# A change to a kernel

A Trainium2 kernel in Tile for eight cores. Each change is traced through the code before it is run; then its result is given, and at the end why.

## The inputs

From the reference program:

~~~python
kernel_name = 'mk_cond_seq_d1_seqx_r4_8a4a62'
~~~

The reference program's inputs, by name, type and shape, before any split over the cores:

~~~text
x: bfloat16 [16, 256, 256]
cond_1024: bfloat16 [16, 256]
L0_cond_adaln_mamba_w: bfloat16 [256, 768]
L0_cond_adaln_mamba_b: bfloat16 [768]
L0_cond_adaln_mlp_w: bfloat16 [256, 768]
L0_cond_adaln_mlp_b: bfloat16 [768]
L0_cond_mlp_w1: bfloat16 [256, 512]
L0_cond_mlp_w2: bfloat16 [256, 512]
L0_cond_mlp_w3: bfloat16 [512, 256]
L0_cond_fwd_in_w: bfloat16 [256, 1024]
L0_cond_fwd_xproj_w: bfloat16 [512, 640]
L0_cond_fwd_dt_bias: bfloat16 [512]
L0_cond_fwd_A_log: bfloat16 [512, 64]
L0_cond_fwd_D: bfloat16 [512]
L0_cond_fwd_out_w: bfloat16 [512, 256]
L0_cond_bwd_in_w: bfloat16 [256, 1024]
L0_cond_bwd_xproj_w: bfloat16 [512, 640]
L0_cond_bwd_dt_bias: bfloat16 [512]
L0_cond_bwd_A_log: bfloat16 [512, 64]
L0_cond_bwd_D: bfloat16 [512]
L0_cond_bwd_out_w: bfloat16 [512, 256]
~~~

## The kernel

This version passes the check below.

~~~python
from concourse import mybir
BF = mybir.dt.bfloat16
F32 = mybir.dt.float32
ALU = mybir.AluOpType
ACTF = mybir.ActivationFunctionType
ENG = mybir.EngineType
EPS = 1e-5
PRE = "L0_cond_"
DIRS = ("fwd", "bwd")
T = 512
L = 256
TC = 8
def input_shard_spec():
    ax = ("core_a", "core_b", "hbm")
    return {"x": (ax, None, None), "cond_1024": (ax, None)}
def kernel(tc, ins, outs):
    nc = tc.nc
    W = {k[len(PRE):]: v[:] for k, v in ins.items() if k.startswith(PRE)}
    x, cond, out = ins["x"][:], ins["cond_1024"][:], outs[0][:]
    with tc.sbuf_pool(name="const", bufs=1) as cp:
        IJ = cp.tile([128, 3, 128], BF, name="IJ")
        M32 = cp.tile([128, 32], BF, name="M32")
        M64 = cp.tile([128, 64], BF, name="M64")
        ones = cp.tile([1, 128], BF, name="ones")
        nc.gpsimd.memset(IJ[:], 0.0)
        def diag(ap, n, base, step):
            nc.gpsimd.affine_select(out=ap, in_=ap, pattern=[[step, n]], compare_op=ALU.not_equal, fill=1.0, base=base, channel_multiplier=1)
        diag(IJ[:, 0, :], 128, 0, -1)
        diag(IJ[:, 1, 0:64], 64, -63, 1)
        diag(IJ[:, 1, 64:128], 64, -127, 1)
        diag(IJ[:, 2, 64:128], 64, 0, -1)
        diag(IJ[:, 2, 0:64], 64, -64, -1)
        nc.gpsimd.memset(M32[:], 0.0)
        for l in range(4):
            diag(M32[:], 32, -32 * l, -1)
        nc.gpsimd.memset(M64[:], 0.0)
        for l in range(2):
            diag(M64[:], 64, -64 * l, -1)
        nc.gpsimd.memset(ones[:], 1.0)
        mhalf = cp.tile([128, 4], F32, name="mhalf")
        nc.gpsimd.memset(mhalf[:], -0.5)
        xt = cp.tile([128, 4, 256], BF, name="xt")
        ow, dD = {}, {}
        xs, sz, dtX, Ut, Ax, dcb, yg, ysb, CT, bc = {}, {}, {}, {}, {}, {}, {}, {}, {}, {}
        for d in DIRS:
            xs[d] = cp.tile([128, 4, T], BF, name=f"xs_{d}")
            sz[d] = cp.tile([128, 4, T], BF, name=f"sz_{d}")
            dtX[d] = cp.tile([128, 8, L], BF, name=f"dtX_{d}")
            Ut[d] = cp.tile([128, 4, 512], BF, name=f"Ut_{d}")
            Ax[d] = cp.tile([128, 2, 8, 64], BF, name=f"Ax_{d}")
            dcb[d] = cp.tile([128, 4, 64], BF, name=f"dcb_{d}")
            CT[d] = cp.tile([128, L], BF, name=f"CT_{d}")
            bc[d] = cp.tile([128, 4, 128], BF, name=f"bc_{d}")
            ysb[d] = cp.tile([128, 4, 512], BF, name=f"ysb_{d}")
            dD[d] = cp.tile([128, 4, 128], BF, name=f"dD_{d}")
            ow[d] = cp.tile([128, 4, 256], BF, name=f"ow_{d}")
        g1 = cp.tile([128, 256], F32, name="g1")
        g2 = cp.tile([128, 256], F32, name="g2")
        m2 = cp.tile([128, 4, 2], F32, name="m2")
        def layernorm(pool, src, name):
            st = pool.tile([128, 4, 6], F32, name=f"st_{name}")
            mv = pool.tile([128, 4, 2], F32, name=f"mv_{name}")
            rs = pool.tile([128, 4], F32, name=f"rs_{name}")
            xn = pool.tile([128, 4, 256], BF, name=f"xn_{name}")
            for k in range(4):
                nc.vector.bn_stats(out=st[:, k, :], in_=src[:, k, :])
                nc.vector.bn_aggr(out=mv[:, k, :], in_=st[:, k, :])
            nc.vector.tensor_scalar(out=rs[:], in0=mv[:, :, 1], scalar1=EPS, scalar2=None, op0=ALU.add)
            nc.gpsimd.tensor_tensor(out=rs[:], in0=rs[:], in1=mhalf[:], op=ALU.pow)
            for k in range(4):
                nc.vector.tensor_scalar(out=xn[:, k, :], in0=src[:, k, :], scalar1=mv[:, k, 0:1], scalar2=rs[:, k:k + 1], op0=ALU.subtract, op1=ALU.mult)
            return xn
        CH = [1, 2, 2, 2, 4, 4, 4, 4] + [TC] * 29
        CT0 = [1 + sum(CH[:c]) for c in range(len(CH))]
        CHUNK = [0] + [c for c, n in enumerate(CH) for _ in range(n)]
        GN = [min(8, 16 // n) for n in CH]
        NB = [32 // g for g in GN]
        END = [sum(NB[:c + 1]) for c in range(len(CH))]
        ORDER = [(c, f, g0, r) for c, n in enumerate(CH) for f in range(2) for g0 in range(0, 8, GN[c]) for r in range(2)]
        Bx, E, A, Y, H, TMP, Cx = {}, {}, {}, {}, {}, {}, {}
        with (
            tc.sbuf_pool(name="early", bufs=1) as ep,
            tc.psum_pool(name="psA", bufs=2) as psA,
            tc.manual_schedule(engines={ENG.PE, ENG.DVE, ENG.Activation, ENG.Pool}),
        ):
            emitted = 0
            def make_B(d, tb, h, lo, hi, eng):
                if lo == 0:
                    Bx[d, tb, h] = ep.tile([128, 32, 64], BF, name=f"Bx_{d}", bufs=2)
                n = hi - lo
                eng.tensor_tensor(out=Bx[d, tb, h][:, lo:hi], in0=bc[d][:, tb, 0:64].unsqueeze(1).to_broadcast([128, n, 64]), in1=M64[:, 32 * h + lo:32 * h + hi].unsqueeze(2).to_broadcast([128, n, 64]), op=ALU.mult)
            def put_C(d, tb, h):
                view = Cx[d, h][:].rearrange("p (t s) -> p t s", s=65)[:, :, 32 * h]
                t0 = tb * 64 + h * 32
                nc.gpsimd.tensor_copy(out=view, in_=CT[d][:, t0:t0 + 32])
            def make_E(d, c, eng):
                e = E[d, c] = ep.tile([128, 8, TC, 32], BF, name=f"E_{d}", bufs=2)
                n, t0 = CH[c], CT0[c]
                eng.tensor_tensor(out=e[:, :, 0:n], in0=dtX[d][:, :, t0:t0 + n].unsqueeze(3).to_broadcast([128, 8, n, 32]), in1=M32[:].unsqueeze(1).unsqueeze(1).to_broadcast([128, 8, n, 32]), op=ALU.mult)
            def bank():
                nonlocal emitted
                if emitted >= len(ORDER):
                    return
                c, f, g0, r = ORDER[emitted]
                emitted += 1
                d, n = DIRS[f], CH[c]
                G = GN[c]
                if g0 == 0 and r == 0:
                    A[d, c] = ep.tile([128, TC, 512], BF, name=f"A_{d}", bufs=3)
                ag = psA.tile([128, 512], F32, name="arg")
                R = slice(r * 64, r * 64 + 64)
                for g in range(G):
                    for b in range(2):
                        nc.tensor.matmul(ag[b * 64:b * 64 + 64, g * 32 * n:(g + 1) * 32 * n], lhsT=Ax[d][R, b, g0 + g, :], rhs=E[d, c][R, g0 + g, 0:n].rearrange("p t e -> p (t e)"), start=True, stop=True)
                o = A[d, c][:, 0:n].rearrange("p t (g r e) -> p g t r e", g=8, r=2)[:, g0:g0 + G, :, r, :]
                nc.scalar.activation(out=o, in_=ag[:, 0:G * n * 32].rearrange("p (g t e) -> p g t e", g=G, t=n), func=ACTF.Exp, scale=-1.0)
                if g0 + G == 8 and r == 1 and c + 2 < len(CH):
                    make_E(d, c + 2, nc.gpsimd)
            adw, inx, inz, xpw, alog, dtb, Dk, adT, adr, hT, dtbf = {}, {}, {}, {}, {}, {}, {}, {}, {}, {}, {}
            for s in ("mamba", "mlp"):
                adw[s] = ep.tile([128, 2, 768], BF, name=f"adw_{s}")
                adT[s] = ep.tile([128, 4], BF, name=f"adT_{s}")
                adr[s] = ep.tile([1, 256], BF, name=f"adr_{s}")
            for d in DIRS:
                inz[d] = ep.tile([128, 2, 512], BF, name=f"inz_{d}")
                xpw[d] = ep.tile([128, 4, 640], BF, name=f"xpw_{d}")
                hT[d] = ep.tile([128, 2, 4, 2, 64], BF, name=f"hT_{d}")
                Dk[d] = ep.tile([128, 4], BF, name=f"Dk_{d}")
            cT = ep.tile([128, 2, 2], BF, name="cT")
            cB = ep.tile([128, 2, 2, 64], BF, name="cB")
            S = ep.tile([128, 2, 2, 128], BF, name="S")
            u, dt = sz, ysb
            def modvec(ps, s, m):
                for c in range(4):
                    o = ps[:, 2 * c:2 * c + 2]
                    for k in range(2):
                        nc.tensor.matmul(o, lhsT=adw[s][:, k, c * 128:(c + 1) * 128], rhs=cT[:, k, :], start=(k == 0), stop=(k == 1))
                pv = ps[:, 0:8].rearrange("p (c b) -> p c b", c=4)
                nc.vector.tensor_tensor(out=m[:], in0=pv, in1=adT[s][:].unsqueeze(2).to_broadcast([128, 4, 2]), op=ALU.add)
                nc.vector.tensor_scalar(out=m[:, 2:4, :], in0=m[:, 2:4, :], scalar1=1.0, scalar2=None, op0=ALU.add)
            def gate(s, g):
                ps = psA.tile([128, 512], F32, name="arg")
                for k in range(2):
                    nc.tensor.matmul(ps[:, :256], lhsT=cB[:, k].rearrange("p b i -> p (b i)"), rhs=adw[s][:, k, 512:768], start=(k == 0), stop=False)
                nc.tensor.matmul(ps[:, :256], lhsT=ones[:], rhs=adr[s][:], start=False, stop=True)
                nc.scalar.activation(out=g[:], in_=ps[:, :256], func=ACTF.Copy)
            def zproj(d, m):
                ps = psA.tile([128, 512], F32, name="arg")
                for k in range(2):
                    nc.tensor.matmul(ps[:], lhsT=inz[d][:, k, m * 128:(m + 1) * 128], rhs=hT[d][:, k].rearrange("p a b t -> p (a b t)"), start=(k == 0), stop=(k == 1))
                nc.scalar.activation(out=sz[d][:, m, :], in_=ps[:], func=ACTF.Copy)
            def permute_rest(d, dg):
                ps = psA.tile([128, 512], F32, name="arg")
                tok = dt[d][:, dg, :].rearrange("p (k b i) -> p k b i", k=4, b=2)
                for jj in range(2):
                    for b in range(2):
                        nc.tensor.matmul(ps[:, jj * 192:(jj + 1) * 192], lhsT=S[:, jj, b, :], rhs=tok[:, 1:4, 1 - b, :], start=(b == 0), stop=(b == 1))
                nc.scalar.activation(out=dtX[d][:, 2 * dg:2 * dg + 2, 64:256], in_=ps[:, 0:384].rearrange("p (g t) -> p g t", g=2), func=ACTF.Copy)
            def c_state(ps, d, lo, hi):
                n = (hi - lo) * 64
                for b in range(2):
                    for k in range(4):
                        nc.tensor.matmul(ps[b * 64:(b + 1) * 64, 0:n], lhsT=xpw[d][:, k, 576:640], rhs=xs[d][:, k, :].rearrange("p (k b i) -> p k b i", k=4, b=2)[:, lo:hi, 1 - b, :], start=(k == 0), stop=(k == 3))
                return CT[d][:, lo * 64:hi * 64], ps[:, 0:n]
            def c_rest(d):
                o, i_ = c_state(psA.tile([128, 512], F32, name="arg"), d, 1, 4)
                nc.scalar.activation(out=o, in_=i_, func=ACTF.Copy)
            def u_tok(ps, d, tb):
                for m in range(4):
                    nc.tensor.matmul(ps[:, m * 128:(m + 1) * 128], lhsT=u[d][:, m, tb * 128:(tb + 1) * 128], rhs=IJ[:, 0, :], start=True, stop=True)
            def u_rest(d, tb):
                ps = psA.tile([128, 512], F32, name="arg")
                u_tok(ps, d, tb)
                nc.scalar.activation(out=Ut[d][:, tb, :], in_=ps[:], func=ACTF.Copy)
            with (
                tc.sbuf_pool(name="pre", bufs=1) as pp,
                tc.psum_pool(name="psP", bufs=6) as ps0,
            ):
                def misc():
                    return ps0.tile([128, 512], F32, name="misc")
                def load(eng, dst, src):
                    eng.dma_start(out=dst, in_=src)
                def kp(w):
                    return w.rearrange("(k p) n -> p k n", p=128)
                c2 = pp.tile([2, 256], BF, name="c2")
                for d in DIRS:
                    inx[d] = pp.tile([128, 2, 512], BF, name=f"inx_{d}")
                    alog[d] = pp.tile([128, 4, 64], BF, name=f"alog_{d}")
                    dtb[d] = pp.tile([128, 4], BF, name=f"dtb_{d}")
                load(nc.scalar, c2[:], cond)
                load(nc.sync, xt[0:64], x[1].rearrange("(k p) d -> p k d", p=64))
                load(nc.scalar, xt[64:128], x[0].rearrange("(k p) d -> p k d", p=64))
                load(nc.sync, adw["mamba"][:], kp(W["adaln_mamba_w"]))
                load(nc.scalar, adT["mamba"][:], W["adaln_mamba_b"][0:512].rearrange("(k p) -> p k", p=128))
                for d in DIRS:
                    load(nc.sync, alog[d][:], kp(W[f"{d}_A_log"]))
                for d in DIRS:
                    load(nc.sync, inx[d][:], kp(W[f"{d}_in_w"][:, 0:512]))
                for d in DIRS:
                    load(nc.scalar, dtb[d][:], W[f"{d}_dt_bias"].rearrange("(k p) -> p k", p=128))
                for d in DIRS:
                    load(nc.sync, xpw[d][:], kp(W[f"{d}_xproj_w"]))
                for d in DIRS:
                    load(nc.sync, inz[d][:], kp(W[f"{d}_in_w"][:, 512:1024]))
                load(nc.sync, adw["mlp"][:], kp(W["adaln_mlp_w"]))
                for s in ("mamba", "mlp"):
                    load(nc.sync, adr[s][:], W[f"adaln_{s}_b"][512:768].unsqueeze(0))
                load(nc.sync, adT["mlp"][:], W["adaln_mlp_b"][0:512].rearrange("(k p) -> p k", p=128))
                for d in DIRS:
                    load(nc.sync, Dk[d][:], W[f"{d}_D"].rearrange("(k p) -> p k", p=128))
                for d in DIRS:
                    load(nc.sync, ow[d][:], kp(W[f"{d}_out_w"]))
                wz = ysb["fwd"][:, 0, :]
                nc.vector.memset(wz, 0.0)
                def warm(n, cols=512):
                    ps = misc()
                    for _ in range(n):
                        nc.tensor.matmul(ps[:, 0:cols], lhsT=wz[:, 0:128], rhs=wz[:, 0:cols], start=True, stop=True)
                warm(8)
                st = pp.tile([128, 4, 6], F32, name="st")
                mv = pp.tile([128, 4, 2], F32, name="mv")
                rs = pp.tile([128, 4], F32, name="rs")
                xn = pp.tile([128, 4, 256], BF, name="xn")
                nc.gpsimd.memset(S[:], 0.0)
                for jj in range(2):
                    for b in range(2):
                        nc.gpsimd.tensor_copy(out=S[:, jj, b, :].rearrange("p (r c e) -> p r c e", r=2, c=2)[:, :, b, :], in_=IJ[:, 0, jj * 64:jj * 64 + 64].rearrange("p (r e) -> p r e", r=2))
                ps = misc()
                for k in range(2):
                    nc.tensor.matmul(ps[:, 2 * k:2 * k + 2], lhsT=c2[:, k * 128:(k + 1) * 128], rhs=IJ[0:2, 2, 64:66], start=True, stop=True)
                for bp in range(2):
                    nc.vector.tensor_copy(out=cT[:, :, bp], in_=ps[:, 0:4].rearrange("p (k b) -> p k b", k=2)[:, :, 1 - bp])
                for k in range(4):
                    nc.vector.bn_stats(out=st[:, k, :], in_=xt[:, k, :])
                    nc.vector.bn_aggr(out=mv[:, k, :], in_=st[:, k, :])
                nc.vector.tensor_scalar(out=rs[:], in0=mv[:, :, 1], scalar1=EPS, scalar2=None, op0=ALU.add)
                nc.gpsimd.tensor_tensor(out=rs[:], in0=rs[:], in1=mhalf[:], op=ALU.pow)
                m1 = pp.tile([128, 4, 2], F32, name="m1")
                modvec(misc(), "mamba", m1)
                for k in range(4):
                    nc.vector.tensor_scalar(out=xn[:, k, :], in0=xt[:, k, :], scalar1=mv[:, k, 0:1], scalar2=rs[:, k:k + 1], op0=ALU.subtract, op1=ALU.mult)
                Ae = {d: pp.tile([128, 4, 64], BF, name=f"Ae_{d}") for d in DIRS}
                for d in DIRS:
                    nc.scalar.activation(out=Ae[d][:], in_=alog[d][:], func=ACTF.Exp)
                nc.scalar.preload_act_table(ACTF.Silu)
                warm(6)
                def spread_A(d):
                    for b in range(2):
                        ps = misc()
                        for jj in range(2):
                            nc.tensor.matmul(ps[:, jj * 256:(jj + 1) * 256], lhsT=S[:, jj, b, :], rhs=Ae[d][:].rearrange("p g s -> p (g s)"), start=True, stop=True)
                        nc.scalar.activation(out=Ax[d][:, b].rearrange("p (g j) s -> p j g s", j=2), in_=ps[:].rearrange("p (j g s) -> p j g s", j=2, g=4), func=ACTF.Copy)
                for f, d in enumerate(DIRS):
                    for dm in range(2):
                        ps = misc()
                        for tb in range(4):
                            o = (tb, 3 - tb)[f]
                            nc.tensor.matmul(ps[:, o * 128:(o + 1) * 128], lhsT=xn[:, tb, dm * 128:(dm + 1) * 128], rhs=IJ[:, f, :], start=True, stop=True)
                        for bp in range(2):
                            o = hT[d][:, dm, :, bp, :]
                            i_ = ps[:].rearrange("p (k b i) -> p k b i", k=4, b=2)[:, :, bp, :]
                            if bp == 0:
                                nc.vector.tensor_scalar(out=o, in0=i_, scalar1=m1[:, 2 + dm, bp:bp + 1], scalar2=m1[:, dm, bp:bp + 1], op0=ALU.mult, op1=ALU.add)
                            else:
                                nc.scalar.activation(out=o, in_=i_, func=ACTF.Identity, scale=m1[:, 2 + dm, bp:bp + 1], bias=m1[:, dm, bp:bp + 1])
                warm(3)
                for d in DIRS:
                    for m in range(4):
                        ps = misc()
                        for k in range(2):
                            nc.tensor.matmul(ps[:], lhsT=inx[d][:, k, m * 128:(m + 1) * 128], rhs=hT[d][:, k].rearrange("p a b t -> p (a b t)"), start=(k == 0), stop=(k == 1))
                        nc.scalar.activation(out=xs[d][:, m, :], in_=ps[:], func=ACTF.Silu)
                for d in DIRS:
                    dtbf[d] = pp.tile([128, 4], F32, name=f"dtbf_{d}")
                    nc.vector.tensor_copy(out=dtbf[d][:], in_=dtb[d][:])
                for d in DIRS:
                    for h in range(2):
                        Cx[d, h] = ep.tile([128, 32 * 65], BF, name=f"Cx_{d}{h}")
                        nc.gpsimd.memset(Cx[d, h][:], 0.0)
                def xproj(d, o, m, lo, hi):
                    for k in range(4):
                        nc.tensor.matmul(o, lhsT=xpw[d][:, k, m * 128:(m + 1) * 128], rhs=xs[d][:, k, lo:hi], start=(k == 0), stop=(k == 3))
                def soft(d, m, lo, hi, i_):
                    nc.scalar.activation(out=dt[d][:, m, lo:hi], in_=i_, func=ACTF.Softplus, bias=dtbf[d][:, m:m + 1])
                def bc_tok(d, lo, hi):
                    ps = misc()
                    for tb in range(lo, hi):
                        for k in range(4):
                            nc.tensor.matmul(ps[:, tb * 128:(tb + 1) * 128], lhsT=xs[d][:, k, tb * 128:(tb + 1) * 128], rhs=xpw[d][:, k, 512:640], start=(k == 0), stop=(k == 3))
                    nc.vector.tensor_copy(out=bc[d][:, lo:hi].rearrange("p a b -> p (a b)"), in_=ps[:, lo * 128:hi * 128])
                def permute0(d):
                    ps = misc()
                    for g in range(8):
                        tok = dt[d][:, g // 2, 0:128].rearrange("p (b i) -> p b i", b=2)
                        for b in range(2):
                            nc.tensor.matmul(ps[:, g * 64:(g + 1) * 64], lhsT=S[:, g % 2, b, :], rhs=tok[:, 1 - b, :], start=(b == 0), stop=(b == 1))
                    nc.vector.tensor_copy(out=dtX[d][:, :, 0:64], in_=ps[:].rearrange("p (g t) -> p g t", g=8))
                for d in DIRS:
                    ps = misc()
                    for m in range(4):
                        xproj(d, ps[:, m * 128:(m + 1) * 128], m, 0, 128)
                    for m in range(4):
                        soft(d, m, 0, 128, ps[:, m * 128:(m + 1) * 128])
                    nc.vector.tensor_tensor(out=u[d][:, :, 0:128], in0=dt[d][:, :, 0:128], in1=xs[d][:, :, 0:128], op=ALU.mult)
                for d in DIRS:
                    for m in range(4):
                        ps = misc()
                        xproj(d, ps[:, 0:384], m, 128, 512)
                        soft(d, m, 128, 512, ps[:, 0:384])
                    permute0(d)
                    make_E(d, 0, nc.vector)
                    bc_tok(d, 0, 1)
                    make_B(d, 0, 0, 0, 8, nc.vector)
                    ps = misc()
                    u_tok(ps, d, 0)
                    nc.vector.tensor_copy(out=Ut[d][:, 0, :], in_=ps[:])
                    spread_A(d)
                for d in DIRS:
                    make_E(d, 1, nc.vector)
                for _ in range(END[0]):
                    bank()
                for d in DIRS:
                    o, i_ = c_state(misc(), d, 0, 1)
                    nc.vector.tensor_copy(out=o, in_=i_)
                    put_C(d, 0, 0)
                for _ in range(NB[1]):
                    bank()
                for d in DIRS:
                    make_B(d, 0, 0, 8, 32, nc.gpsimd)
                for d in DIRS:
                    bc_tok(d, 1, 4)
                    prod = pp.tile([128, 4, 64], F32, name="prod")
                    cb = pp.tile([128, 4], F32, name="cb")
                    nc.vector.tensor_tensor(out=prod[:], in0=bc[d][:, :, 0:64], in1=bc[d][:, :, 64:128], op=ALU.mult)
                    nc.vector.tensor_reduce(out=cb[:], in_=prod[:], axis=mybir.AxisListType.X, op=ALU.add)
                    nc.vector.tensor_tensor(out=dcb[d][:], in0=M64[:].unsqueeze(1).to_broadcast([128, 4, 64]), in1=cb[:].unsqueeze(2).to_broadcast([128, 4, 64]), op=ALU.mult)
                for d in DIRS:
                    nc.vector.tensor_tensor(out=u[d][:, :, 128:512], in0=dt[d][:, :, 128:512], in1=xs[d][:, :, 128:512], op=ALU.mult)
            with (
                tc.sbuf_pool(name="scan", bufs=1, reuse_waits="tile") as sp,
                tc.psum_pool(name="psS", bufs=2, reuse_waits="tile") as ps1,
            ):
                def outer(d, t):
                    H[d, t] = ps1.tile([128, 512], F32, name=f"H_{d}")
                    tb, tt = divmod(t, 64)
                    h, i = divmod(tt, 32)
                    for b in range(2):
                        q = slice((1 - b) * 64, (1 - b) * 64 + 64)
                        nc.tensor.matmul(H[d, t][b * 64:b * 64 + 64, :], lhsT=Bx[d, tb, h][q, i, :], rhs=Ut[d][q, tb, :], start=True, stop=(t == 0))
                def cbterm(tb):
                    for f, d in enumerate(DIRS):
                        Y[d, tb] = ps1.tile([128, 512], F32, name=f"Y_{d}", bufs=1)
                        for b in range(2):
                            q = slice((1 - b) * 64, (1 - b) * 64 + 64)
                            p = b ^ f
                            nc.tensor.matmul(Y[d, tb][p * 64:p * 64 + 64, :], lhsT=dcb[d][q, tb, :], rhs=Ut[d][q, tb, :], start=True, stop=False)
                def cterm(t, b):
                    tb, tt = divmod(t, 64)
                    h, i = divmod(tt, 32)
                    q = slice(b * 64, b * 64 + 64)
                    for f, d in enumerate(DIRS):
                        p = b ^ f
                        nc.tensor.matmul(Y[d, tb][p * 64:p * 64 + 64, :], lhsT=Cx[d, h][q, i * 64:(i + 1) * 64], rhs=TMP[d, t][q, :], start=False, stop=(tt == 63))
                    if b == 1:
                        return
                    if tt == 63:
                        for d in DIRS:
                            nc.scalar.activation(out=ysb[d][:, tb, :], in_=Y[d, tb][:], func=ACTF.Copy)
                    if tt % 32 == 31 and tb + 1 < 4:
                        for d in DIRS:
                            make_B(d, tb + 1, h, 0, 32, nc.gpsimd)
                            put_C(d, tb + 1, h)
                LEAD = 4
                for t in (1, 0):
                    for d in DIRS:
                        outer(d, t)
                pend = [(t, b) for t in range(1, L) for b in (1, 0)]
                hold = 10
                def drain(t):
                    nonlocal hold
                    if hold > 0:
                        hold -= 1
                        if hold == 4:
                            cbterm(pend[0][0] // 64)
                        return
                    for _ in range(2 if pend and pend[0][0] < t - 1 else 1):
                        if not pend or pend[0][0] >= t:
                            return
                        ct, b = pend.pop(0)
                        cterm(ct, b)
                        if ct % 64 == 63 and b == 0:
                            hold = 8
                            return
                def late_pool():
                    for d in DIRS:
                        put_C(d, 0, 1)
                        make_B(d, 0, 1, 0, 32, nc.gpsimd)
                def late_misc():
                    nc.gpsimd.tensor_copy(out=cB[:], in_=cT[:].unsqueeze(3).to_broadcast([128, 2, 2, 64]))
                    for d in DIRS:
                        nc.gpsimd.tensor_tensor(out=dD[d][:], in0=IJ[:, 0:1, :].to_broadcast([128, 4, 128]), in1=Dk[d][:].unsqueeze(2).to_broadcast([128, 4, 128]), op=ALU.mult)
                def modvec2():
                    modvec(psA.tile([128, 512], F32, name="arg"), "mlp", m2)
                jobs = [(12 + 2 * (4 * f + m), permute_rest, (d, m)) for f, d in enumerate(DIRS) for m in range(4)]
                jobs += [(28, c_rest, (d,)) for d in DIRS]
                jobs += [(32 + 6 * tb, u_rest, (d, tb)) for tb in range(1, 4) for d in DIRS]
                jobs += [(66 + 4 * (4 * f + m), zproj, (d, m)) for f, d in enumerate(DIRS) for m in range(4)]
                jobs += [(120, modvec2, ()), (132, gate, ("mamba", g1)), (136, gate, ("mlp", g2))]
                silu_done = False
                last = 0
                for t in range(1, L):
                    if t == 14:
                        late_pool()
                    if t == 100:
                        late_misc()
                    for f, d in enumerate(DIRS):
                        tmp = TMP[d, t] = sp.tile([128, 512], BF, name=f"tmp_{d}", bufs=8)
                        c = CHUNK[t]
                        i = t - CT0[c]
                        nc.vector.tensor_tensor(out=tmp[:], in0=H[d, t - 1][:], in1=A[d, c][:, i, :], op=ALU.mult)
                        if t + 1 < L:
                            if t + 2 < L:
                                outer(d, t + 1)
                            for b in range(2):
                                q = slice(b * 64, b * 64 + 64)
                                nc.tensor.matmul(H[d, t][q, :], lhsT=IJ[q, 0, b * 64:b * 64 + 64], rhs=tmp[q, :], start=False, stop=True)
                        if jobs and jobs[0][0] <= t and 2 * t + f >= last + 3 and hold == 0:
                            last = 2 * t + f
                            _, fn, args = jobs.pop(0)
                            fn(*args)
                            continue
                        drain(t)
                        goal = END[c] + (NB[c + 1] * (2 * i + f + 1) // (2 * CH[c]) if c + 1 < len(CH) else 0)
                        pair = emitted < len(ORDER) and ORDER[emitted][3] == f
                        for _ in range(2 if emitted < goal + LEAD else pair):
                            if emitted < len(ORDER) and ORDER[emitted][0] <= CHUNK[t - 1] + 2:
                                bank()
                        if emitted == len(ORDER) and not silu_done:
                            silu_done = True
                            for e in DIRS:
                                nc.scalar.activation(out=sz[e][:], in_=sz[e][:], func=ACTF.Silu)
                while pend:
                    drain(L + 1)
        with (
            tc.sbuf_pool(name="tail", bufs=1, reuse_waits="tile") as tp,
            tc.psum_pool(name="psT", bufs=6, reuse_waits="tile") as ps2,
        ):
            def tmisc():
                return ps2.tile([128, 512], F32, name="tmisc")
            w1 = tp.tile([128, 2, 512], BF, name="w1")
            w2 = tp.tile([128, 2, 512], BF, name="w2")
            w3 = tp.tile([128, 4, 256], BF, name="w3")
            nc.sync.dma_start(out=w1[:], in_=W["mlp_w1"].rearrange("(k p) n -> p k n", p=128))
            nc.sync.dma_start(out=w2[:], in_=W["mlp_w2"].rearrange("(k p) n -> p k n", p=128))
            nc.sync.dma_start(out=w3[:], in_=W["mlp_w3"].rearrange("(k p) n -> p k n", p=128))
            for f, d in enumerate(DIRS):
                yg[d] = tp.tile([128, 4, T], BF, name=f"yg_{d}")
                for tb in range(4):
                    ps = tmisc()
                    for dg in range(4):
                        o = ps[:, dg * 128:(dg + 1) * 128]
                        nc.tensor.matmul(o, lhsT=ysb[d][:, tb, dg * 128:(dg + 1) * 128], rhs=IJ[:, (2, 0)[f], :], start=True, stop=False)
                        nc.tensor.matmul(o, lhsT=dD[d][:, dg, :], rhs=xs[d][:, dg, tb * 128:(tb + 1) * 128], start=False, stop=True)
                    s = slice(tb * 128, (tb + 1) * 128)
                    nc.vector.tensor_tensor(out=yg[d][:, :, s], in0=ps[:].rearrange("p (g t) -> p g t", g=4), in1=sz[d][:, :, s], op=ALU.mult)
            ob = tp.tile([128, 4, 256], BF, name="ob")
            for k in range(4):
                ps = tmisc()
                for dg in range(4):
                    nc.tensor.matmul(ps[:, :256], lhsT=yg["bwd"][:, dg, k * 128:(k + 1) * 128], rhs=ow["bwd"][:, dg, :], start=(dg == 0), stop=(dg == 3))
                nc.vector.tensor_copy(out=ob[:, k, :], in_=ps[:, :256])
            x1 = tp.tile([128, 4, 256], F32, name="x1")
            for k in range(4):
                ps = tmisc()
                nc.tensor.matmul(ps[:, :256], lhsT=IJ[:, 1, :], rhs=ob[:, 3 - k, :], start=True, stop=False)
                for dg in range(4):
                    nc.tensor.matmul(ps[:, :256], lhsT=yg["fwd"][:, dg, k * 128:(k + 1) * 128], rhs=ow["fwd"][:, dg, :], start=False, stop=(dg == 3))
                nc.vector.tensor_tensor(out=x1[:, k, :], in0=ps[:, :256], in1=g1[:], op=ALU.mult)
                nc.vector.tensor_tensor(out=x1[:, k, :], in0=x1[:, k, :], in1=xt[:, k, :], op=ALU.add)
            xn2 = layernorm(tp, x1, "ln2")
            h2T = tp.tile([128, 2, 4, 128], BF, name="h2T")
            for dm in range(2):
                ps = tmisc()
                for tb in range(4):
                    nc.tensor.matmul(ps[:, tb * 128:(tb + 1) * 128], lhsT=xn2[:, tb, dm * 128:(dm + 1) * 128], rhs=IJ[:, 0, :], start=True, stop=True)
                for bp in range(2):
                    s = slice(bp * 64, bp * 64 + 64)
                    nc.vector.tensor_scalar(out=h2T[:, dm, :, s], in0=ps[:].rearrange("p (k t) -> p k t", k=4)[:, :, s], scalar1=m2[:, 2 + dm, bp:bp + 1], scalar2=m2[:, dm, bp:bp + 1], op0=ALU.mult, op1=ALU.add)
            gT = tp.tile([128, 4, T], BF, name="gT")
            for m in range(4):
                p1 = tmisc()
                for k in range(2):
                    nc.tensor.matmul(p1[:], lhsT=w1[:, k, m * 128:(m + 1) * 128], rhs=h2T[:, k].rearrange("p a b -> p (a b)"), start=(k == 0), stop=(k == 1))
                sg1 = tp.tile([128, T], BF, name="sg1", bufs=2)
                nc.scalar.activation(out=sg1[:], in_=p1[:], func=ACTF.Silu)
                p2 = tmisc()
                for k in range(2):
                    nc.tensor.matmul(p2[:], lhsT=w2[:, k, m * 128:(m + 1) * 128], rhs=h2T[:, k].rearrange("p a b -> p (a b)"), start=(k == 0), stop=(k == 1))
                nc.vector.tensor_tensor(out=gT[:, m, :], in0=p2[:], in1=sg1[:], op=ALU.mult)
            fin = tp.tile([128, 4, 256], BF, name="fin")
            for k in range(4):
                ps = tmisc()
                for m in range(4):
                    nc.tensor.matmul(ps[:, :256], lhsT=gT[:, m, k * 128:(k + 1) * 128], rhs=w3[:, m, :], start=(m == 0), stop=(m == 3))
                ft = tp.tile([128, 256], F32, name="ft", bufs=2)
                nc.vector.tensor_tensor(out=ft[:], in0=ps[:, :256], in1=g2[:], op=ALU.mult)
                nc.vector.tensor_tensor(out=fin[:, k, :], in0=ft[:], in1=x1[:, k, :], op=ALU.add)
            every = tp.tile([128, 8, 1024], BF, name="every")
            with tc.collective(replica_groups=[list(range(8))], shared_outs=[every[:]], sems=1) as cc:
                (recv,) = cc.sems
                cc.remote_dma_broadcast_einops(every[:], fin[:].rearrange("p k d -> p (k d)"), remote_sem=recv, repeat="R p f -> S p R f")
                cc.wait_inc(recv, 16, acquire=[every[:]])
            for r in range(8):
                for bp in range(2):
                    eng = (nc.sync, nc.scalar)[(r + bp) % 2]
                    eng.dma_start(out=out[2 * r + 1 - bp].rearrange("(k p) d -> p k d", p=64), in_=every[bp * 64:bp * 64 + 64, r, :].rearrange("p (k d) -> p k d", k=4))
~~~

## The check

Each version is built for the chip and then run in the instruction-level simulator with its race detector on. The run must end, and the outputs must be finite and agree with the reference within bounds. A version can fail by a data race, a semaphore race, a deadlock, NaN or inf, wrong values, a read of memory that it has not written, or a refusal by the build. The simulator fills memory that was never written with NaN and refuses most reads of bytes that still belong to an earlier tile. Tile gives a tile its slot at its first write; tiles of one tag take their slots in the order in which the code first writes them, while other ready work may be reordered; a deadlock over slots is found when the kernel is built.

## Change 1, to the kernel above

~~~diff
--- before.py
+++ after.py
@@ -243,13 +243,15 @@
                 for d in DIRS:
                     nc.scalar.activation(out=Ae[d][:], in_=alog[d][:], func=ACTF.Exp)
                 nc.scalar.preload_act_table(ACTF.Silu)
-                warm(6)
                 def spread_A(d):
                     for b in range(2):
                         ps = misc()
                         for jj in range(2):
                             nc.tensor.matmul(ps[:, jj * 256:(jj + 1) * 256], lhsT=S[:, jj, b, :], rhs=Ae[d][:].rearrange("p g s -> p (g s)"), start=True, stop=True)
                         nc.scalar.activation(out=Ax[d][:, b].rearrange("p (g j) s -> p j g s", j=2), in_=ps[:].rearrange("p (j g s) -> p j g s", j=2, g=4), func=ACTF.Copy)
+                for d in DIRS:
+                    spread_A(d)
+                warm(4)
                 for f, d in enumerate(DIRS):
                     for dm in range(2):
                         ps = misc()
@@ -314,26 +316,26 @@
                     ps = misc()
                     u_tok(ps, d, 0)
                     nc.vector.tensor_copy(out=Ut[d][:, 0, :], in_=ps[:])
-                    spread_A(d)
                 for d in DIRS:
                     make_E(d, 1, nc.vector)
+                for d in DIRS:
+                    o, i_ = c_state(misc(), d, 0, 1)
+                    nc.vector.tensor_copy(out=o, in_=i_)
+                for d in DIRS:
+                    bc_tok(d, 1, 4)
+                    prod = pp.tile([128, 4, 64], F32, name=f"prod_{d}")
+                    cb = pp.tile([128, 4], F32, name=f"cb_{d}")
+                    nc.vector.tensor_tensor(out=prod[:], in0=bc[d][:, :, 0:64], in1=bc[d][:, :, 64:128], op=ALU.mult)
+                    nc.vector.tensor_reduce(out=cb[:], in_=prod[:], axis=mybir.AxisListType.X, op=ALU.add)
+                    nc.vector.tensor_tensor(out=dcb[d][:], in0=M64[:].unsqueeze(1).to_broadcast([128, 4, 64]), in1=cb[:].unsqueeze(2).to_broadcast([128, 4, 64]), op=ALU.mult)
                 for _ in range(END[0]):
                     bank()
                 for d in DIRS:
-                    o, i_ = c_state(misc(), d, 0, 1)
-                    nc.vector.tensor_copy(out=o, in_=i_)
                     put_C(d, 0, 0)
                 for _ in range(NB[1]):
                     bank()
                 for d in DIRS:
                     make_B(d, 0, 0, 8, 32, nc.gpsimd)
-                for d in DIRS:
-                    bc_tok(d, 1, 4)
-                    prod = pp.tile([128, 4, 64], F32, name="prod")
-                    cb = pp.tile([128, 4], F32, name="cb")
-                    nc.vector.tensor_tensor(out=prod[:], in0=bc[d][:, :, 0:64], in1=bc[d][:, :, 64:128], op=ALU.mult)
-                    nc.vector.tensor_reduce(out=cb[:], in_=prod[:], axis=mybir.AxisListType.X, op=ALU.add)
-                    nc.vector.tensor_tensor(out=dcb[d][:], in0=M64[:].unsqueeze(1).to_broadcast([128, 4, 64]), in1=cb[:].unsqueeze(2).to_broadcast([128, 4, 64]), op=ALU.mult)
                 for d in DIRS:
                     nc.vector.tensor_tensor(out=u[d][:, :, 128:512], in0=dt[d][:, :, 128:512], in1=xs[d][:, :, 128:512], op=ALU.mult)
             with (
@@ -376,21 +378,42 @@
                         outer(d, t)
                 pend = [(t, b) for t in range(1, L) for b in (1, 0)]
                 hold = 10
-                def drain(t):
+                def can_c(t):
+                    return hold == 0 and pend and pend[0][0] < t
+                def next_c():
                     nonlocal hold
+                    ct, b = pend.pop(0)
+                    cterm(ct, b)
+                    if ct % 64 == 63 and b == 0:
+                        hold = 8
+                def can_a(t):
+                    return emitted < len(ORDER) and ORDER[emitted][0] <= CHUNK[t - 1] + 2
+                def unit(t, f, goal):
+                    nonlocal hold
+                    n = 2 * t + f
                     if hold > 0:
                         hold -= 1
                         if hold == 4:
                             cbterm(pend[0][0] // 64)
-                        return
-                    for _ in range(2 if pend and pend[0][0] < t - 1 else 1):
-                        if not pend or pend[0][0] >= t:
-                            return
-                        ct, b = pend.pop(0)
-                        cterm(ct, b)
-                        if ct % 64 == 63 and b == 0:
-                            hold = 8
-                            return
+                    late = goal + LEAD - emitted
+                    if not can_c(t):
+                        nC, nA = 0, 2 if late > -8 else 0
+                    else:
+                        lag = n - 2 * pend[0][0] - 3 + pend[0][1]
+                        match = can_a(t) and ORDER[emitted][3] == f
+                        nC, nA = 1, 1 if match else 0
+                        if lag >= 2 and (late <= -2 or n % 4 == 0 or lag >= 8):
+                            nC, nA = 2, (0 if late <= -2 else nA)
+                        elif not match and (late > 2 or n % 4 == 2 and late > 0):
+                            nA = 2
+                        elif late > 3 and n % 4 == 2:
+                            nA = 2
+                    for _ in range(nC):
+                        if can_c(t):
+                            next_c()
+                    for _ in range(nA):
+                        if can_a(t):
+                            bank()
                 def late_pool():
                     for d in DIRS:
                         put_C(d, 0, 1)
@@ -424,23 +447,19 @@
                             for b in range(2):
                                 q = slice(b * 64, b * 64 + 64)
                                 nc.tensor.matmul(H[d, t][q, :], lhsT=IJ[q, 0, b * 64:b * 64 + 64], rhs=tmp[q, :], start=False, stop=True)
-                        if jobs and jobs[0][0] <= t and 2 * t + f >= last + 3 and hold == 0:
+                        if jobs and jobs[0][0] <= t and 2 * t + f >= last + 3 and hold == 0 and (not pend or 2 * t - 2 * pend[0][0] < 8):
                             last = 2 * t + f
                             _, fn, args = jobs.pop(0)
                             fn(*args)
                             continue
-                        drain(t)
                         goal = END[c] + (NB[c + 1] * (2 * i + f + 1) // (2 * CH[c]) if c + 1 < len(CH) else 0)
-                        pair = emitted < len(ORDER) and ORDER[emitted][3] == f
-                        for _ in range(2 if emitted < goal + LEAD else pair):
-                            if emitted < len(ORDER) and ORDER[emitted][0] <= CHUNK[t - 1] + 2:
-                                bank()
+                        unit(t, f, goal)
                         if emitted == len(ORDER) and not silu_done:
                             silu_done = True
                             for e in DIRS:
                                 nc.scalar.activation(out=sz[e][:], in_=sz[e][:], func=ACTF.Silu)
                 while pend:
-                    drain(L + 1)
+                    next_c()
         with (
             tc.sbuf_pool(name="tail", bufs=1, reuse_waits="tile") as tp,
             tc.psum_pool(name="psT", bufs=6, reuse_waits="tile") as ps2,
~~~

### Trace

1. Hunks in diff order.
   - `warm(6)` becomes `warm(4)`, and `spread_A` runs for both directions before the `xn` transposes (tag `misc`, writes `Ax`).
   - After `make_E(d, 1, ...)`, the `c_state` copies and the `bc_tok(d, 1, 4)`/`prod`/`cb`/`dcb` block now stand before the first `bank()` calls, with `prod_{d}` and `cb_{d}` named per direction.
   - `drain` is replaced by `can_c`, `next_c`, `can_a` and `unit`, which also decides how many `bank()` calls follow.
   - The job condition gains `2 * t - 2 * pend[0][0] < 8`.
   - The bank loop is replaced by `unit(t, f, goal)`, and the end loop calls `next_c()`.

2. `spread_A` moved. It reads `S` (memset and copies on Pool above it) and `Ae` (both Exp activations directly above). It writes `Ax`, whose first reader is `bank()`, much later. Its `misc` banks are emptied by ScalarE in the same order as PE fills them. This closes.

3. The moved setup block. `c_state(misc(), d, 0, 1)` reads `xpw` and `xs`, both complete. `prod` reads all four blocks of `bc`: block 0 from `bc_tok(d, 0, 1)` in the preceding loop, blocks 1 to 3 from the call just above it. `put_C(d, 0, 0)` still follows the `CT` copy. The evacuations are on VectorE and wait on nothing issued later. The new names add about 1 KiB per partition. This closes.

4. Can the C terms fall so far behind that `tmp` (bufs=8) is never released? With n = 2t+f, the next term has lag n − index − 2, and the write at t needs the term of t−8 to be issued already, so trouble begins at lag 13. The first hold leaves lag 7 at n=11. Jobs need t−p < 4, so they raise lag to about 6 at most, and n%4==0 takes one off. The last early job is listed for t=50, so lag has dropped to a small value by ct=63. The following hold adds 7, giving about 8 or 9, where `lag >= 8` forces two terms. No blocked slot appears.

5. Does `while pend: next_c()` lose the last `cbterm`? The hold after ct=191 counts down inside the loop near t=193 to 200, reaching `hold == 4` there. This closes.

6. The bank pace is the remaining part. `CH` gives first steps CT0 = 1, 2, 4, 6, 8, 12, 16, 20, 24. `NB` is 4 for chunks 0 to 3, 8 for chunks 4 to 7, and 16 from chunk 8 on. END = 4, 8, 12, 16, 24, 32, 40, 48, 64. In `ORDER` the forward half of a chunk comes first, and r equals emitted mod 2. The multiply at (t, f) reads `A[d, c][:, i, :]`, all 512 columns, so every bank of that direction must be issued earlier. Question: does `unit` meet this at each chunk start?

7. First trips. Before the loop emitted = 8. During the hold two banks go out where `can_a` allows: n=2 gives 10, n=3 gives 12, n=4 and 5 give none, n=6 gives 14, n=7 gives 16, n=8 and 9 none, n=10 gives 18. At n=11 the hold reaches 0, lag is 7, late = 16+4−18 = 2, r=0 differs from f=1, so nA=0. Then n=12 gives 19, n=13 gives 20, n=14 gives 22 (late 6, n%4==2), n=15 gives 24 (no match, late 6). Chunk 4 starts at n=16 and needs 24: met exactly.

8. Chunk 4: n=16 to 23 give 25, 26, 28, 30, 31, 32, 33, 34. Chunk 5 needs 32: met. The term index is 18 at n=24, so lag is 4.

9. Chunk 5: n=24 is a job (p=9, 12−9=3), so emitted stays 34. n=25 gives 36, 26 gives 37, 27 gives 38, 28 gives 39 with two terms, 29 is a job, 30 gives 41, 31 gives 42. Chunk 6 needs 40: met. Chunk 6: n=32 gives 43, 33 is a job, 34 gives 45, 35 gives 46, 36 gives 47, 37 is a job, 38 gives 49, 39 gives 50. Chunk 7 needs 48: met.

10. Chunk 7 lasts 8 units, n=40 to 47, and the next chunk has 16 banks, so goal rises by 2 per unit (50 to 64).
    - n=40: late 4, match, two terms, nA=1, giving 51.
    - n=41: job (listed for t=20), still 51.
    - n=42: late 7, r=1 and f=0 differ, nA=2, giving 53.
    - n=43: late 7, r=1 matches f=1, and 43%4 is 3, so nA=1, giving 54.
    - n=44: late 8; the first branch is taken since n%4==0 and lag≥2, nA stays 1, giving 55.
    - n=45: job (listed for t=22), still 55.
    - n=46: late 11, no match, giving 57.
    - n=47: late 11, match, giving 58.

11. t=24 begins chunk 8. At n=48 the forward half needs 56, and 58 is enough. That unit has r=0 matching f=0 and n%4==0, so nA=1 and emitted becomes 59. At n=49 the multiply reads `A["bwd", 8][:, 0, :]`, whose banks are entries 56 to 63. Only 56, 57 and 58 have been issued. Five of eight banks are written by `Exp` activations that stand later in the program.

12. Could a job count off by one rescue this? With no jobs in chunk 7, starting from 50, the units give 51, 52, 54, 56, 57, 58, 60, 62, and 63 after n=48: still below 64. The `late` branches never reach two banks in every unit while terms are available. The old loop issued two per unit whenever `emitted < goal + LEAD`, which the new code does not.

13. What does the early read meet? The tile `A_bwd` of chunk 8 has its slot from its first write (entry 56), and with bufs=3 that slot held chunk 5. The columns of g0=2 r=1 and of g0=4 and 6 at i=0 have no write from the new tile. A dependency from a later write cannot order an earlier read behind it; it only makes that write follow the read. No wait cycle arises: the later `Exp` waits on the multiply, and the multiply waits only on past writes.

14. Weighing: the setup moves close, the lag bound holds, and the end loop is complete. The chunk 8 read at t=24 is fixed by program order, so it occurs on every schedule. The forecast is a read of bytes the tile has not written, still belonging to the earlier `A_bwd` tile; wrong values would only be a later consequence.

Verdict before the run: it reads memory that it has not written, or goes out of bounds (chance of passing: 4 in 100).

### Result

The version read memory that it had not written, or went out of bounds.

~~~text
concourse.bass_interp.WorkerFailure: Worker process crashed during simulation: 1 (exit code 1), 2 (exit code 1), 3 (exit code 1), 4 (exit code 1), 5 (exit code 1), 6 (exit code 1), 7 (exit code 1), 8 (exit code 1)
Worker 1 raised RuntimeError: Attempt to read data for sbuf tensor A_bwd_1773 (id: 165) accessed memory that's potentially conflicting with
- A_bwd_1222 (line 109, id: 124)
(The other workers' errors are in this exception's `raised`, and on stderr.)
~~~

## Trying a fix

Step 11 found it: at t=24 the multiply reads A_bwd_1773 with 59 banks issued instead of 64, so it meets bytes of the earlier A_bwd_1222, allocated at line 109. The repair must issue each direction's required banks before its multiply, jobs and later chunks included.

~~~diff
--- before.py
+++ after.py
@@ -441,4 +441,7 @@
                         c = CHUNK[t]
                         i = t - CT0[c]
+                        need = END[c] - (NB[c] // 2 if f == 0 else 0)
+                        while emitted < need:
+                            bank()
                         nc.vector.tensor_tensor(out=tmp[:], in0=H[d, t - 1][:], in1=A[d, c][:, i, :], op=ALU.mult)
                         if t + 1 < L:
~~~

Forward comes first in ORDER, so END[c] - NB[c] // 2 covers its half and END[c] both halves; every multiply then follows its Exp writes. Forced banks never pass chunk c, so A[c-3] has had its last reads, and E is already made. The two arg slots are freed by earlier activations. The remaining risk is the C-term lag after a hold, where tmp has 8 slots; recounted, it stays below 13. Chance of passing: 90 in 100.

The patched version passed the check.

The run confirms that all reads and values are in order once the two halves of a chunk's banks are forced ahead of their multiplies; the patched version was not run on a chip. The loop cures the fault at each chunk start and keeps `unit`. It gives up the even spreading of banks where `unit` falls behind, since the missing ones then stand together before a multiply. The hunks of the change were not tested one by one.

## Why change 1 failed

The rule comes from the code: the VectorE multiply at step t reads all 512 columns of `A[d, c][:, i, :]`, so that direction's `bank()` calls for chunk c must stand before it in program order. Before the change, a unit without a job could issue two banks while `emitted < goal + LEAD`, and that kept these reads covered. The new `unit` often issues one bank or none while C terms are ready, and job units still issue none, so at n = 49 only 59 of the 64 banks that the backward multiply needs stand before it. A chip would be harmed: the multiply would take stale decay factors.

The trace in hindsight. The forecast was right, and steps 10 and 11 decided it. The recount of steps 7 to 10 gives the same numbers: 24 at n = 16, 34 after n = 23, 50 after n = 39, 58 after n = 47, with jobs at n = 24, 29, 33, 37, 41 and 45. Step 12's path without jobs also recounts to 63. The result bears out step 13: the early read stops the simulator and does not become a wait cycle. Step 4's lag bound was traced only partly by hand; the patched version keeps the C-term branch and ran through.

To carry over. When a change rewrites the rule that paces a producer interleaved with its consumer in program order, count the producer's calls unit by unit up to each chunk start, job units and parity cases included, above all where the needed banks per chunk double; or force the missing calls ahead of the read, as the patch does.
